# Half selection in the sync engine's read-back of attention output blocks from DRAM scratch

A Trainium2 kernel in raw Bass, reviewed for correctness before it was run.

## The reference

~~~python
import numpy as np
import jax
import jax.numpy as jnp
def _softmax(x, axis=-1):
    return jax.nn.softmax(x, axis=axis)
def _gelu(x):
    return jax.nn.gelu(x, approximate=True)
def _silu(x):
    return jax.nn.silu(x)
def _sigmoid(x):
    return jax.nn.sigmoid(x)
def _layernorm(x, axis=-1, eps=1e-05):
    m = jnp.mean(x, axis=axis, keepdims=True)
    v = jnp.var(x, axis=axis, keepdims=True)
    return (x - m) / jnp.sqrt(v + eps)
def _scatter_add(tgt, idx, src, axis=0):
    return tgt.at[idx].add(src)
def _segment_sum(src, seg, n):
    return jax.ops.segment_sum(src, seg, n)
kernel_name = 'mk_adj_preln_d1_adj_r2_2ffb13'
def setup_inputs(seed: int=0):
    np.random.seed(seed)
    _w = jnp.asarray
    def _rec_inputs():
        import jax
        import jax.numpy as jnp
        _gk = jax.random.key(seed)
        x = -0.0001538 + 1 * jax.random.normal(jax.random.fold_in(_gk, 1), (64, 128, 384), jnp.float32)
        _a = jax.random.bernoulli(jax.random.fold_in(_gk, 2), 0.125, (64, 128, 128))
        _af = _a.astype(jnp.float32)
        _af = _af * jax.random.uniform(jax.random.fold_in(_gk, 3), (64, 128, 128), jnp.float32, 0.05, 0.999992)
        adj = _af
        return (x, adj)
    x, adj = _rec_inputs()
    def _L0_gnn_setup():
        import jax, jax.numpy as jnp
        import numpy as np
        B, N, D, H = (8, 512, 384, 12)
        HD = D // H
        def _split_heads(x):
            b, n, _ = x.shape
            return x.reshape(b, n, H, HD).transpose(0, 2, 1, 3)
        key = jax.random.key(seed)
        ks = jax.random.split(key, 10)
        input_graph = jax.random.normal(ks[0], (B, N, D), dtype=jnp.float32)
        u = jax.random.uniform(ks[1], (B, N, N), dtype=jnp.float32)
        keep = jax.random.uniform(ks[2], (B, N, N)) < 0.15
        adj = jnp.where(keep, u, 0.0)
        s = 1.0 / np.sqrt(D)
        Wq = jax.random.normal(ks[3], (D, D), dtype=jnp.float32) * s
        bq = jnp.zeros((D,), dtype=jnp.float32)
        Wk = jax.random.normal(ks[4], (D, D), dtype=jnp.float32) * s
        bk = jnp.zeros((D,), dtype=jnp.float32)
        Wv = jax.random.normal(ks[5], (D, D), dtype=jnp.float32) * s
        bv = jnp.zeros((D,), dtype=jnp.float32)
        beta = jnp.asarray(0.1, dtype=jnp.float32)
        return {'input_graph': input_graph, 'adj': adj, 'Wq': Wq, 'bq': bq, 'Wk': Wk, 'bk': bk, 'Wv': Wv, 'bv': bv, 'beta': beta}
    _L0_gnn_all = _L0_gnn_setup()
    _L0_gnn_in = {k: v for k, v in _L0_gnn_all.items() if k in ('Wq', 'bq', 'Wk', 'bk', 'Wv', 'bv', 'beta')}
    del _L0_gnn_all
    return {'x': x, 'adj': adj, 'L0_gnn_Wq': _L0_gnn_in['Wq'], 'L0_gnn_bq': _L0_gnn_in['bq'], 'L0_gnn_Wk': _L0_gnn_in['Wk'], 'L0_gnn_bk': _L0_gnn_in['bk'], 'L0_gnn_Wv': _L0_gnn_in['Wv'], 'L0_gnn_bv': _L0_gnn_in['bv'], 'L0_gnn_beta': _L0_gnn_in['beta']}
def reference(x, adj, L0_gnn_Wq, L0_gnn_bq, L0_gnn_Wk, L0_gnn_bk, L0_gnn_Wv, L0_gnn_bv, L0_gnn_beta):
    import jax
    import jax.numpy as jnp
    def _L0_gnn_ref(input_graph, adj, Wq, bq, Wk, bk, Wv, bv, beta):
        import jax, jax.numpy as jnp
        import numpy as np
        B, N, D, H = (8, 512, 384, 12)
        HD = D // H
        def _split_heads(x):
            b, n, _ = x.shape
            return x.reshape(b, n, H, HD).transpose(0, 2, 1, 3)
        q = _split_heads(input_graph @ Wq + bq)
        k = _split_heads(input_graph @ Wk + bk)
        v = _split_heads(input_graph @ Wv + bv)
        scores = jnp.einsum('bhqd,bhkd->bhqk', q, k) / jnp.sqrt(jnp.asarray(HD, input_graph.dtype))
        adj_e = adj[:, None, :, :]
        scores = scores + beta * adj_e
        scores = jnp.where(adj_e > 0, scores, jnp.asarray(-9000000000000000.0, scores.dtype))
        probs = jax.nn.softmax(scores, axis=-1)
        out = jnp.einsum('bhqk,bhkd->bhqd', probs, v)
        return out.transpose(0, 2, 1, 3).reshape(input_graph.shape[0], input_graph.shape[1], D)
    h = jnp.maximum(_layernorm(x, axis=-1), 0.0)
    x = x + _L0_gnn_ref(h, adj, L0_gnn_Wq, L0_gnn_bq, L0_gnn_Wk, L0_gnn_bk, L0_gnn_Wv, L0_gnn_bv, L0_gnn_beta)
    return x
_drawn_inputs = setup_inputs
def setup_inputs(seed=0):
    import zlib
    import numpy as np
    out = dict(_drawn_inputs(seed))
    spreads = {'L0_gnn_bq': (0.0, 0.8), 'L0_gnn_bk': (0.0, 0.8), 'L0_gnn_bv': (0.0, 0.1)}
    factors = {}
    for name, (base, spread) in spreads.items():
        noise = np.random.default_rng([zlib.crc32(name.encode()), seed]).standard_normal(out[name].shape)
        drawn = base * np.exp(spread * noise) if base else spread * noise
        out[name] = jnp.asarray(drawn.astype(out[name].dtype))
    for name, factor in factors.items():
        out[name] = (out[name] * factor).astype(out[name].dtype)
    return out
~~~

## The kernel before

This version produced NaN or inf:

~~~text
NonfiniteError: out_rows has 24576 nan elements, 100%
~~~

Parts that the change does not touch are left out, as marked.

~~~python
from contextlib import ExitStack
import concourse.bass as bass
from concourse import mybir
F32 = mybir.dt.float32
F32R = mybir.dt.float32r
ALU = mybir.AluOpType
ACT = mybir.ActivationFunctionType
HEADS = 12
GROUP = 4
EPS = 1e-5
MASKED = -9.0e15
LARGEST = 3.4028234663852886e38
TURN = -1.0
MASK_ORDER = [1, 0, 2, 3]
RING = 8
LOADS = [[0], [1, 2], [3], []]
READS = [[0, 1], [2, 3], [0, 1], [2, 3]]
QK_UNITS = 6
STRETCH_1 = [[(0, 0, 7)], [(1, 4, 9), (2, 0, 2)], [(3, 0, 7)], [(4, 5, 9), (5, 0, 3)]]
STRETCH_2 = [[(0, 7, 9), (1, 0, 4)], [(2, 2, 9)], [(3, 7, 9), (4, 0, 5)], [(5, 3, 9)]]
STORE_0 = [[], [], [2], []]
STORE_1 = [[], [1], [], [4]]
STORE_Q = [[], [], [], [5]]
STORE_2 = [[0], [], [3], []]
WARM = [8, 2, 2, 3, 7]
SPLIT_ORDER = [0, 1, 2, 3, 4, 6, 5, 7, 8]
def gnn_attention(nc, x, adj, wq, bq, wk, bk, wv, bv, beta, out):
    B, N, D = x.shape
    HD = D // HEADS
    P = 128
    KC = D // P
    HC = P // HD
    NG = B // GROUP
    SCALE = float(HD) ** -0.5
    assert N == P and D % P == 0 and P % HD == 0 and KC == 3 and HC == 4 and NG == 16
    FIRST_LOOP, LAST_LOOP = 2, NG - 5
    FIRST_F = B - GROUP - 2
    x_v = x.rearrange("(g s) t d -> t g s d", s=GROUP)
    adj_v = adj.rearrange("(g s) q k -> q g s k", s=GROUP)
    with ExitStack() as ctx:
        def sb(name, shape, dt=F32):
            return ctx.enter_context(nc.sbuf_tensor(name, shape, dt))
        def pb(name, shape):
            return ctx.enter_context(nc.psum_tensor(name, shape, F32))
        def sem(name):
            return ctx.enter_context(nc.semaphore(name))
# ... lines 47 to 64 left out
        RUN = 2 * KC * HD
        xhat_blocks = sb("xhat_blocks", [P, 2 * HC * RUN])
        xhat_rows = nc.dram_tensor("xhat_rows", [2, P, HC * RUN], F32, kind="Internal").ap()
# ... lines 68 to 76 left out
        FOUR = HC * HD
        probs_blocks = sb("probs_blocks", [P, HC * FOUR])
        probs_rows = nc.dram_tensor("probs_rows", [2, P, HC * FOUR], F32, kind="Internal").ap()
# ... lines 80 to 83 left out
        rinv = sb("rinv", [P, GROUP, HEADS])
        probsT = sb("probsT", [P, KC, HC * N])
        outT = sb("outT", [P, D])
        SIX = 2 * KC * HD
        out_blocks = sb("out_blocks", [P, HC * SIX])
        out_rows = nc.dram_tensor("out_rows", [2, P, HC * SIX], F32, kind="Internal").ap()
        later = w_raw.rearrange("p k n -> p (k n)")
        out_moved = later[:, 0:2 * HC * SIX].rearrange("p (i n) -> p i n", i=2)
        y = later[:, 2 * HC * SIX:2 * HC * SIX + GROUP * D].rearrange("p (i n) -> p i n", i=GROUP)
        S_ps = pb("S_ps", [P, HC, 512])
        PT_ps = pb("PT_ps", [P, 2, 512])
        G_ps = pb("G_ps", [P, 2, 512])
        v_ps = S_ps[:, 1, 0:D]
        outT_ps = PT_ps[:, 1, 0:D]
        out_ps = PT_ps[:, 1, 0:D]
        w_loaded, const_loaded = [sem(f"w_loaded{c}") for c in range(3)], sem("const_loaded")
        ident_zeroed, ident_ready = sem("ident_zeroed"), sem("ident_ready")
        consts_set = sem("consts_set")
        w_first = sem("w_first")
        w_hi_ready, w_lo_dve, w_lo_pool = sem("w_hi_ready"), sem("w_lo_dve"), sem("w_lo_pool")
        bq_ready, beta_ready = sem("bq_ready"), sem("beta_ready")
        x_first = [sem(f"x_first{i}") for i in range(GROUP + 1)]
        x_loaded = [sem(f"x_loaded{i}") for i in range(2)]
        adj_loaded = [sem(f"adj_loaded{i}") for i in range(2)]
        bn6_ready, stats_ready, eps_added, rstd_ready = sem("bn6_ready"), sem("stats_ready"), sem("eps_added"), sem("rstd_ready")
        xhat_ready, hT_in_psum = sem("xhat_ready"), sem("hT_in_psum")
        rows_written = [sem(f"rows_written{i}") for i in range(2)]
        blocks_moved, hT_ready = [sem(f"blocks_moved{i}") for i in range(2)], sem("hT_ready")
        h_hi_stored, h_lo_stored = sem("h_hi_stored"), sem("h_lo_stored")
        qk_in_psum = sem("qk_in_psum")
        qk_stored = sem("qk_stored")
        mask_ready, bias_ready = sem("mask_ready"), sem("bias_ready")
        v_in_psum, v_stored = sem("v_in_psum"), sem("v_stored")
        scores_in_psum, mask_begun = sem("scores_in_psum"), sem("mask_begun")
        masked_one, masked_two, masked = sem("masked_one"), sem("masked_two"), sem("masked")
        probs_ready = [sem(f"probs_ready{m}") for m in range(KC)]
        probs_rows_written, probs_blocks_moved = sem("probs_rows_written"), [sem(f"probs_blocks_moved{i}") for i in range(2)]
        pT_in_psum = [sem(f"pT_in_psum{m}") for m in range(KC)]
        pT_stored = [sem(f"pT_stored{m}") for m in range(KC)]
        pv_done, outT_stored, out_in_psum = sem("pv_done"), sem("outT_stored"), sem("out_in_psum")
        out_rows_written, out_blocks_moved = sem("out_rows_written"), [sem(f"out_blocks_moved{i}") for i in range(2)]
        rinv_ready, normalised, y_ready = sem("rinv_ready"), sem("normalised"), sem("y_ready")
        third_pv, third_outT, third_out = sem("third_pv"), [sem(f"third_outT{m}") for m in range(KC)], sem("third_out")
        third_normalised, third_ready = sem("third_normalised"), sem("third_ready")
        out_written = [sem(f"out_written{i}") for i in range(GROUP)]
        class Slot:
            def __init__(self, i, off, s):
                self.i, self.off, self.s = i, off, s
                self.static = isinstance(i, int)
                n = 2 * i + off if self.static else FIRST_LOOP
                self.X = n < FIRST_LOOP
                self.M = FIRST_LOOP <= n <= NG - 2
                self.T = self.X or self.M
                self.P = 0 <= n <= NG - 1
                self.A = 1 <= n <= NG
                self.E = 0 <= 4 * (n - 1) + s - 1 < B
                self.O = 0 <= 4 * (n - 1) + s - 2 < B
                self.F = self.static and n >= NG
                self.L = self.O and not self.E
                self.R = self.E and not self.F
                self.Q = self.A and self.P and not (n == NG - 1 and s == GROUP - 1)
                self.W = self.O and not self.F
                first_f = n == NG and s == 0
                self.pairs_before = 4 * (n - 1) + s - 2 > 0
                self.moved = [2] * (not self.F and 4 * (n - 1) + s - 4 >= 0) + [2, 1] * first_f
                self.turned = [0] * (self.F and self.O and not self.L)
                self.between = self.A or s == GROUP - 1
                self.closing = self.P and s == GROUP - 1
                self.par = off % 2
                self.t = self.count(1)
                self.a = self.count(-1)
                self.e = self.a - 1
                self.o = self.a - 2
                if self.static and not self.T:
                    self.t = B
                self.norms, self.stats = [self.count(2)], [self.count(2) + 1]
                if self.static:
                    if n == -1:
                        self.norms, self.stats = [], [GROUP] if s == GROUP - 1 else []
                    elif n == 0:
                        self.norms, self.stats = [self.t], [self.t + 1] + [12] * (s == GROUP - 1)
                    elif n == 1:
                        self.norms, self.stats = [8 + s, 12 + s], [9 + s, 13 + s] if s < GROUP - 1 else [16]
                    self.norms, self.stats = [q for q in self.norms if q < B], [q for q in self.stats if q < B]
            def count(self, d):
                return 8 * self.i + (4 * (self.off + d) + self.s)
            def groups(self, d):
                return 2 * self.i + (self.off + d)
            def pairs(self, d):
                return self.i + ((self.off + d) // 2 + 1)
            def units(self, u):
                return 12 * self.i + (QK_UNITS * self.off + u)
            def moved_before(self):
                return 4 * self.i + (2 * (self.off - 1) + (self.s - 1) // 2)
            def ring(self, d, s):
                half, low = (self.off + d) // 2, (self.off + d) % 2
                return ((self.i + half) % (RING // 2)) * (2 * GROUP * D) + (low * GROUP + s) * D
            def written(self, d):
                return 2 * self.i + (self.off - 1 + (self.s - 2 - d) // GROUP)
            def pairs_written(self):
                return 4 * self.i + (2 * (self.off - 1) + (self.s - 2) // 2)
            def place(self, q):
                if self.static:
                    return q % (2 * GROUP), q % (RING * GROUP) * D
                if q is self.norms[0]:
                    return self.par * GROUP + self.s, self.ring(2, self.s)
                s = self.s + 1
                return (self.par * GROUP + s) % (2 * GROUP), self.ring(2, s) if s < GROUP else self.ring(3, 0)
        def order(q):
            if isinstance(q, int) and 2 <= q // GROUP <= 3:
                return 2 * GROUP + 2 * (q % GROUP) + q // GROUP - 2
            return q
        def outT_last(m):
            return S_ps[:, m, 0:N]
        def pT_bank(z, m):
            if z.F:
                return (PT_ps[:, 0, :], G_ps[:, 0, :], G_ps[:, 1, :])[m]
            return PT_ps[:, m - 1, :]
        def transposed(z, m):
            return z.e + 1 - (B - GROUP - 1 if m == 0 else 0)
        def loads(g):
            return 64 * (g // 2) if g % 2 == 0 else 64 * (g // 2) + 16
        def started(count):
            return not isinstance(count, int) or count > 0
        def blocks_of(tile, s):
            pair = tile[:, s // 2 * HC * RUN:(s // 2 + 1) * HC * RUN]
            return pair.rearrange("p (c s k e) -> p s c k e", c=HC, s=2, k=KC)[:, s % 2, :, :, :]
        def hT_bank(z):
            return S_ps[:, 0 if z.A else z.s, 0:D]
        def hT_of(z):
            return hT[:, z.s % 2, :] if z.M else hT_bank(z)
        def all_slots(body):
            for n in range(-1, NG + 1):
                for s in range(GROUP):
                    body(Slot(n // 2, n % 2, s))
            for s in range(2):
                body(Slot((NG + 1) // 2, (NG + 1) % 2, s))
        def slots(eng, body):
            for n in range(-1, FIRST_LOOP):
                for s in range(GROUP):
                    body(Slot(n // 2, n % 2, s))
            with eng.Fori(FIRST_LOOP // 2, (LAST_LOOP + 1) // 2) as i:
                for off in range(2):
                    for s in range(GROUP):
                        body(Slot(i, off, s))
            for n in range(LAST_LOOP + 1, NG + 1):
                for s in range(GROUP):
                    body(Slot(n // 2, n % 2, s))
            for s in range(2):
                body(Slot((NG + 1) // 2, (NG + 1) % 2, s))
        block = ctx.enter_context(nc.Block())
        @block.sync
        def _(sp):
            def load_first(q):
                sp.dma_start(x_ring[:, q * D:(q + 1) * D], x[q, :, :]).then_inc(x_first[q], 16)
            def load_weights(c, w, first, last, landed):
                sp.dma_start(w_raw[:, :, c * D + first:c * D + last], w.rearrange("(k p) n -> p k n", p=P)[:, :, first:last]).then_inc(landed, 16)
            for q in range(GROUP):
                load_first(q)
            load_weights(0, wq, 0, P, w_first)
            load_weights(0, wq, P, D, w_loaded[0])
            load_first(GROUP)
            with nc.allow_non_contiguous_dma(reason="bias columns, once"):
                sp.dma_start(bq_raw[:, :], bq.rearrange("(m p) -> p m", p=P)).then_inc(const_loaded, 16)
                sp.dma_start(bk_col[:, :], bk.rearrange("(m p) -> p m", p=P)).then_inc(const_loaded, 16)
            sp.dma_start(bv_rows[:, :], bv.rearrange("(a n) -> a n", a=1).broadcast_to([P, D])).then_inc(const_loaded, 16)
            sp.dma_start(beta_col[:, :], beta.rearrange("(a n) -> a n", a=1).broadcast_to([P, 1])).then_inc(const_loaded, 16)
            load_weights(1, wk, 0, D, w_loaded[1])
            sp.dma_start(x_ring[:, (GROUP + 1) * D:2 * GROUP * D].rearrange("p (s d) -> p s d", s=GROUP - 1), x_v[:, 1, 1:, :]).then_inc(x_loaded[1], 16)
            load_weights(2, wv, 0, D, w_loaded[2])
            def write_rows(pair):
                sp.dma_start(xhat_rows[pair, :, :], xhat_blocks[:, pair * HC * RUN:(pair + 1) * HC * RUN]).then_inc(rows_written[pair], 16)
            def read_blocks(pair, columns):
                at = pair * HC * RUN
                for c in columns:
                    came = xhat_rows[pair, :, c * RUN:(c + 1) * RUN].rearrange("(r p) n -> p r n", r=HC)
                    goes = xhat_moved[c * HD:(c + 1) * HD, at:at + HC * RUN].rearrange("p (r n) -> p r n", r=HC)
                    sp.dma_start(goes, came).then_inc(blocks_moved[pair], 16)
            def load_ahead(z):
                if z.T and z.s == 1:
                    if started(z.groups(0)):
                        sp.wait_ge(bias_ready, z.count(0) - 1)
                    sp.dma_start(adj_in[(z.par + 1) % 2][:, :, :],
                                 adj_v[:, bass.ds(z.groups(1), 1), :, :].rearrange("q g s k -> q (g s) k")).then_inc(adj_loaded[(z.par + 1) % 2], 16)
                if not (z.static and z.groups(3) >= NG):
                    if z.s == 0:
                        sp.wait_ge(stats_ready, z.count(1) + 2)
                    for q in LOADS[z.s]:
                        sp.dma_start(x_ring[:, bass.ds(z.ring(3, q), D)],
                                     x_v[:, bass.ds(z.groups(3), 1), q, :].rearrange("t g d -> t (g d)")).then_inc(x_loaded[(z.par + 1) % 2], 16)
            def slot(z):
                if z.R:
                    sp.wait_ge(probs_rows_written, 16 * (z.e + 1))
                    for c in range(HC):
                        came = probs_rows[(z.s - 1) % 2, :, c * FOUR:(c + 1) * FOUR].rearrange("(r p) n -> p r n", r=HC)
                        goes = probs_moved[c * HD:(c + 1) * HD, (z.s - 1) % 2, :].rearrange("p (r n) -> p r n", r=HC)
                        sp.dma_start(goes, came).then_inc(probs_blocks_moved[(z.s - 1) % 2], 16)
                if z.W and z.s % 2 == 0 and z.pairs_before or z.F and z.s == 0:
                    sp.wait_ge(out_rows_written, 16 * z.pairs_written())
                    for b in range(HC):
                        came = out_rows[1 - z.s // 2, :, b * SIX:(b + 1) * SIX].rearrange("(j p) n -> p j n", j=HC)
                        goes = out_moved[b * HD:(b + 1) * HD, 1 - z.s // 2, :].rearrange("p (j n) -> p j n", j=HC)
                        sp.dma_start(goes, came).then_inc(out_blocks_moved[1 - z.s // 2], 16)
                load_ahead(z)
                xhat_here = not (z.static and not 1 <= z.groups(0) <= NG - 3)
                if xhat_here and z.s == 2:
                    sp.wait_ge(rows_written[0], 16 * z.groups(0))
                if xhat_here and z.s >= 2:
                    read_blocks(0, READS[z.s])
                if z.M and z.s == 0:
                    sp.wait_ge(rows_written[1], 16 * z.groups(-1))
                if z.M and z.s < 2:
                    read_blocks(1, READS[z.s])
                if xhat_here and z.s % 2 == 1:
                    sp.wait_ge(xhat_ready, order(z.count(2)) + 1)
                    write_rows(z.s // 2)
                if z.W and z.s % 2 == 1:
                    sp.wait_ge(outT_stored, z.o + 1)
                    sp.dma_start(out_rows[1 - z.s // 2, :, :], out_blocks[:, :]).then_inc(out_rows_written, 16)
                if z.Q:
                    sp.wait_ge(probs_ready[0], z.a + 1)
                    sp.dma_start(probs_rows[z.s % 2, :, :], probs_blocks[:, :]).then_inc(probs_rows_written, 16)
                for d in z.moved + z.turned:
                    sp.wait_ge(y_ready, z.o + 1 - d)
                    place = (z.s - 2 - d) % GROUP
                    sp.dma_start(out[bass.ds(z.o - d, 1), :, :].rearrange("b t d -> t (b d)"), y[:, place, :]).then_inc(out_written[place], 16)
                if z.L:
                    for m in range(KC):
                        sp.wait_ge(third_ready, m + 1)
                        sp.dma_start(out[z.o, :, m * P:(m + 1) * P], y[:, GROUP - 1, m * P:(m + 1) * P]).then_inc(out_written[GROUP - 1], 16)
            slots(sp, slot)
            for place in range(GROUP):
                sp.wait_ge(out_written[place], 16 * (NG if place < GROUP - 1 else NG + KC - 1))
        @block.gpsimd
        def _(pool):
            nc.gpsimd.memset(minus_half[:, :], -0.5).then_inc(consts_set, 1)
            nc.gpsimd.memset(eps_col[:, :], EPS).then_inc(consts_set, 1)
            nc.gpsimd.memset(ident[:, :], 0.0).then_inc(ident_zeroed, 1)
            pool.wait_ge(ident_zeroed, 1)
            nc.gpsimd.affine_select(out=ident[:, :], in_=ident[:, :], compare_op=ALU.not_equal, fill=1.0, base=0,
                                    pattern=[[-1, P]], channel_multiplier=1).then_inc(ident_ready, 1)
            pool.wait_ge(consts_set, 2)
            def deviation(q, s):
                pool.wait_ge(stats_ready, order(q) + 1)
                nc.gpsimd.tensor_tensor(var_eps[:, s:s + 1], meanvar[:, s, 1:2], eps_col[:, :], ALU.add).then_inc(eps_added, 1)
                pool.wait_ge(eps_added, order(q) + 1)
                if not isinstance(q, int):
                    pool.wait_ge(xhat_ready, q - 3)
                elif q >= 2 * GROUP:
                    pool.wait_ge(xhat_ready, order(q - 2 * GROUP) + 1)
                nc.gpsimd.tensor_tensor(rstd[:, s:s + 1], var_eps[:, s:s + 1], minus_half[:, :], ALU.pow).then_inc(rstd_ready, 1)
            def weights_low(part):
                pool.wait_ge(w_hi_ready, SPLIT_ORDER.index(part) + 1)
                ws = slice(part * P, (part + 1) * P)
                nc.gpsimd.tensor_tensor(w_lo[:, :, ws], w_raw[:, :, ws], w_hi[:, :, ws].bitcast(F32), ALU.subtract).then_inc(w_lo_pool, 1)
            def slot(z):
                if z.static and z.T and not z.P and z.s == 0:
                    for s in range(GROUP):
                        deviation(s, s)
                    pool.wait_ge(w_lo_dve, 1)
                    weights_low(1)
                    weights_low(2)
                if z.static and z.P and z.groups(0) == 0 and z.s < GROUP - 1:
                    pool.wait_ge(xhat_ready, z.t + 1)
                    weights_low(KC + z.s)
                for d in z.moved + z.turned:
                    back = z.s - 2 - d
                    at = z.ring(-1, back) if back >= 0 else z.ring(-2, GROUP + back)
                    pool.wait_ge(normalised, z.o + 1 - d)
                    place = back % GROUP
                    nc.gpsimd.tensor_tensor(y[:, place, :], y[:, place, :], x_ring[:, bass.ds(at, D)], ALU.add).then_inc(y_ready, 1)
                for q in z.stats:
                    deviation(q, z.place(q)[0])
            slots(pool, slot)
        @block.scalar
        def _(act):
            split = iter(SPLIT_ORDER)
            def weights_high():
                part = next(split)
                act.wait_ge(w_loaded[part // KC] if part else w_first, 16)
                ws = slice(part * P, (part + 1) * P)
                nc.scalar.copy(w_hi[:, :, ws], w_raw[:, :, ws]).then_inc(w_hi_ready, 1)
            weights_high()
            def exponentials(z, m):
                e = (z.s - 1) % 2
                if m == 0:
                    act.wait_ge(masked, z.e + 1)
                    if started(z.e - 1):
                        act.wait_ge(rinv_ready, z.e - 1)
                for j in range(HC):
                    p = probs[:, e, j, m, :]
                    last = nc.scalar.activation(p, p, ACT.Exp, bias=negmax[:, e, j * KC + m:j * KC + m + 1], scale=TURN,
                                                accum_out=rowsum[:, e, m * HC + j:m * HC + j + 1])
                last.then_inc(probs_ready[m], 1)
            def exponentials_ahead(z):
                act.wait_ge(masked, z.a + 1)
                if started(z.a - 1):
                    act.wait_ge(rinv_ready, z.a - 1)
                if started(z.a):
                    act.wait_ge(probs_rows_written, 16 * z.a)
                a = z.s % 2
                blocks = probs_blocks.rearrange("p (c j e) -> p j c e", c=HC, j=HC)
                for j in range(HC):
                    last = nc.scalar.activation(blocks[:, j, :, :], probs[:, a, j, 0, :].rearrange("p (c e) -> p c e", c=HC), ACT.Exp,
                                                bias=negmax[:, a, j * KC:j * KC + 1], scale=TURN, accum_out=rowsum[:, a, j:j + 1])
                last.then_inc(probs_ready[0], 1)
            def store_probsT(z, m):
                act.wait_ge(pT_in_psum[m], transposed(z, m))
                if (z.F or m == 1) and started(z.e):
                    act.wait_ge(pv_done, z.e)
                nc.scalar.copy(probsT[:, m, :], pT_bank(z, m)).then_inc(pT_stored[m], 1)
            def store_qk(z, u):
                act.wait_ge(qk_in_psum, z.units(u + 1))
                if started(z.count(-1) - z.s):
                    act.wait_ge(scores_in_psum, z.count(-1) - z.s)
                if u < KC:
                    nc.scalar.activation(qk[z.par][:, u, :], G_ps[:, u % 2, :], ACT.Identity, bias=bq_scaled[:, u:u + 1],
                                         scale=TURN * SCALE).then_inc(qk_stored, 1)
                else:
                    nc.scalar.activation(qk[z.par][:, u, :], G_ps[:, u % 2, :], ACT.Identity,
                                         bias=bk_col[:, u - KC:u - KC + 1]).then_inc(qk_stored, 1)
            def high_part(z):
                if z.M:
                    act.wait_ge(hT_ready, z.t - 11)
                else:
                    act.wait_ge(hT_in_psum, z.t + 1)
                if z.A:
                    act.wait_ge(v_in_psum, z.a + 1)
                nc.scalar.activation(h_hi[(z.par + 1) % 2][:, :, z.s * N:(z.s + 1) * N],
                                     hT_of(z).rearrange("p (k t) -> p k t", k=KC), ACT.Relu).then_inc(h_hi_stored, 1)
            def slot(z):
                if z.L:
                    act.wait_ge(third_pv, KC)
                    nc.scalar.copy(outT[:, (KC - 1) * N:], outT_last(KC - 1)).then_inc(third_outT[KC - 1], 1)
                if z.T and not z.P:
                    high_part(z)
                if z.E:
                    if z.F:
                        exponentials(z, 0)
                    exponentials(z, 1)
                    if z.F and z.A:
                        store_probsT(z, 0)
                if z.P:
                    for u in STORE_0[z.s]:
                        store_qk(z, u)
                if z.E:
                    exponentials(z, 2)
                    if z.F and not z.A:
                        store_probsT(z, 2)
                if z.P:
                    for u in STORE_1[z.s]:
                        store_qk(z, u)
                if z.Q:
                    exponentials_ahead(z)
                if z.M:
                    high_part(z)
                if z.P:
                    for u in STORE_Q[z.s]:
                        store_qk(z, u)
                if z.E and not z.F:
                    store_probsT(z, 1)
                if z.X and z.P and z.between:
                    high_part(z)
                if z.E and not z.F:
                    store_probsT(z, 2)
                if z.P:
                    for u in STORE_2[z.s]:
                        store_qk(z, u)
                if z.X and z.P and not z.between:
                    high_part(z)
                if z.static and z.T and not z.P and z.s == 1:
                    weights_high()
                if z.static and z.T and not z.P and z.s == GROUP - 1:
                    weights_high()
                    act.wait_ge(const_loaded, 64)
                    nc.scalar.mul(bq_scaled[:, :], bq_raw[:, :], TURN * SCALE).then_inc(bq_ready, 1)
                    act.wait_ge(bq_ready, 1)
                    weights_high()
                if z.static and z.P and z.groups(0) == 0 and z.s < GROUP - 1:
                    weights_high()
                    if z.s < 2:
                        weights_high()
            slots(act, slot)
        @block.vector
        def _(dve):
            def weights_low(part):
                dve.wait_ge(w_hi_ready, SPLIT_ORDER.index(part) + 1)
                ws = slice(part * P, (part + 1) * P)
                nc.vector.tensor_tensor(w_lo[:, :, ws], w_raw[:, :, ws], w_hi[:, :, ws].bitcast(F32), ALU.subtract).then_inc(w_lo_dve, 1)
            def moments(q, at, s):
                nc.vector.bn_stats(bn6[:, s, :], x_ring[:, bass.ds(at, D)]).then_inc(bn6_ready, 1)
            def statistics(q, s):
                dve.wait_ge(bn6_ready, 1).then_inc(bn6_ready, -1)
                nc.vector.bn_aggr(meanvar[:, s, :], bn6[:, s, :]).then_inc(stats_ready, 1)
            def normalise(z, q):
                s, at = z.place(q)
                dve.wait_ge(rstd_ready, order(q) + 1)
                if z.X and q >= GROUP:
                    dve.wait_ge(hT_in_psum, q - 3)
                if isinstance(q, int) and q < 3 * GROUP:
                    goes, came = xhat[:, s % GROUP, :], x_ring[:, bass.ds(at, D)]
                else:
                    goes, came = blocks_of(xhat_blocks, s % GROUP), x_ring[:, bass.ds(at, D)].rearrange("p (k c e) -> p c k e", k=KC, c=HC)
                nc.vector.tensor_scalar(goes, came, meanvar[:, s, 0:1],
                                        rstd[:, s:s + 1], ALU.subtract, ALU.mult).then_inc(xhat_ready, 1)
            def transpose_blocks(z):
# ... lines 490 to 540 left out
            def quotient(z, d):
# ... lines 542 to 544 left out
                if d in z.moved:
                    half = back // 2 % 2
                    dve.wait_ge(out_blocks_moved[half], 16 * HC * (z.written(d) + 1))
                    came = out_moved[:, half, :].rearrange("p (j s n) -> p s j n", j=HC, s=2)[:, z.s % 2 ^ d % 2, :, :].rearrange("p j (m d) -> p j m d", m=KC)
                else:
                    dve.wait_ge(out_in_psum, z.o - FIRST_F + 1)
                    came = out_ps.rearrange("p (j m d) -> p j m d", j=HC, m=KC)
                if started(z.written(d)):
                    dve.wait_ge(out_written[place], 16 * z.written(d))
                nc.vector.tensor_tensor(y[:, place, :].rearrange("p (j m d) -> p j m d", j=HC, m=KC), came,
                                        rinv[:, place, :].rearrange("p (j m) -> p j m", m=KC).unsqueeze(3).broadcast_to([P, HC, KC, HD]),
                                        ALU.mult).then_inc(normalised, 1)
            def add_bv(z):
# ... lines 558 to 571 left out
            def last_output(z):
# ... lines 573 to 580 left out
                for m in range(KC):
                    cols, hs = slice(m * P, (m + 1) * P), slice(m * HC, (m + 1) * HC)
                    dve.wait_ge(third_out, m + 1)
                    nc.vector.tensor_tensor(y[:, GROUP - 1, cols].rearrange("p (h d) -> p h d", d=HD), outT_last(m).rearrange("p (h d) -> p h d", d=HD),
                                            rinv[:, GROUP - 1, hs].unsqueeze(2).broadcast_to([P, HC, HD]), ALU.mult).then_inc(third_normalised, 1)
                    dve.wait_ge(third_normalised, m + 1)
                    nc.vector.tensor_tensor(y[:, GROUP - 1, cols], y[:, GROUP - 1, cols], x_last[:, cols], ALU.add).then_inc(third_ready, 1)
# ... lines 588 to 665 left out
        def _(pe):
# ... lines 667 to 685 left out
            def scores(z):
# ... lines 687 to 695 left out
                for m in range(KC):
                    for j in range(HC):
                        rs = slice(j * HD, (j + 1) * HD)
                        last = nc.tensor.matmul(S_ps[:, j, m * N:(m + 1) * N], qk_a[rs, m, ts], qk_a[rs, KC + m, ts],
                                                start=True, stop=True, tile_position=(j * HD, 0))
                last.then_inc(scores_in_psum, 1)
            def probs_times_v(z):
# ... lines 703 to 707 left out
                for m in range(KC):
                    for j in range(HC):
                        h = j * KC + m if z.W else m * HC + j
                        last = nc.tensor.matmul(outT_ps[j * HD:(j + 1) * HD, m * N:(m + 1) * N], v[:, z.s % 2, h * HD:(h + 1) * HD],
                                                probsT[:, h // HC, h % HC * N:(h % HC + 1) * N], start=True, stop=True, tile_position=(0, j * HD))
                last.then_inc(pv_done, 1)
            def transpose_probs(z, m):
# ... lines 715 to 751 left out
            def last_output(z):
                pe.wait_ge(v_stored, z.o + 1)
                pe.wait_ge(normalised, z.o)
                for m in range(KC):
                    pe.wait_ge(pT_stored[m], z.o + 1)
                    for j in range(HC):
                        h = m * HC + j
                        last = nc.tensor.matmul(outT_last(m)[j * HD:(j + 1) * HD, :], v[:, z.s % 2, h * HD:(h + 1) * HD],
                                                probsT[:, m, j * N:(j + 1) * N], start=True, stop=True, tile_position=(0, j * HD))
                    last.then_inc(third_pv, 1)
                for m in range(KC):
# ... lines 763 to 808 left out
_INS = ['x', 'adj', 'L0_gnn_Wq', 'L0_gnn_bq', 'L0_gnn_Wk', 'L0_gnn_bk', 'L0_gnn_Wv', 'L0_gnn_bv', 'L0_gnn_beta']
def kernel(**inputs):
# ... lines 811 to 816 left out
    for name in _INS:
# ... lines 818 to 821 left out
        args.append(nc.dram_tensor(f"in_{name}_dram", a.shape, _mybir.dt.from_np(a.dtype), kind="ExternalInput").ap())
    out = nc.dram_tensor("out_0_dram", inputs["x"].shape, _mybir.dt.from_np(_np.dtype("float32")), kind="ExternalOutput").ap()
# ... lines 824 to 827 left out
~~~

## The change

Each pair of attention outputs is block-transposed on chip, written to one half of `out_rows` in DRAM, and read back into `out_moved` with its blocks moved to the right partitions. The change selects the half, the destination and the completion semaphore of the read-back with `z.s // 2`, so that slots 0 and 1 of a group work on half 0 and slots 2 and 3 on half 1. This should make the read-back fetch the pair just written and signal the semaphore that the vector engine's `quotient` waits for.

~~~diff
--- before.py
+++ after.py
@@ -280,11 +280,11 @@
                         sp.dma_start(goes, came).then_inc(probs_blocks_moved[(z.s - 1) % 2], 16)
                 if z.W and z.s % 2 == 0 and z.pairs_before or z.F and z.s == 0:
                     sp.wait_ge(out_rows_written, 16 * z.pairs_written())
                     for b in range(HC):
-                        came = out_rows[1 - z.s // 2, :, b * SIX:(b + 1) * SIX].rearrange("(j p) n -> p j n", j=HC)
-                        goes = out_moved[b * HD:(b + 1) * HD, 1 - z.s // 2, :].rearrange("p (j n) -> p j n", j=HC)
-                        sp.dma_start(goes, came).then_inc(out_blocks_moved[1 - z.s // 2], 16)
+                        came = out_rows[z.s // 2, :, b * SIX:(b + 1) * SIX].rearrange("(j p) n -> p j n", j=HC)
+                        goes = out_moved[b * HD:(b + 1) * HD, z.s // 2, :].rearrange("p (j n) -> p j n", j=HC)
+                        sp.dma_start(goes, came).then_inc(out_blocks_moved[z.s // 2], 16)
                 load_ahead(z)
                 xhat_here = not (z.static and not 1 <= z.groups(0) <= NG - 3)
                 if xhat_here and z.s == 2:
                     sp.wait_ge(rows_written[0], 16 * z.groups(0))
~~~

## The check

The check is the build for the chip, then a run in the instruction-level simulator with its race detector on. The run must end, and the outputs must be finite and agree with the reference within bounds. The ways it can end:

A. it passes
B. a data race: two accesses to the same memory (SBUF, PSUM or DRAM) that nothing orders, a PSUM bank conflict among them
C. a semaphore race: a wait that different increments can meet, or an increment or clear that is not ordered with a wait and can change what the wait sees
D. deadlock or hang: instructions wait on each other for ever, whether the build finds the cycle, the simulator stops, or the run times out
E. NaN or inf turns up in an output or on the way
F. wrong values: finite, but they differ from the reference by more than the check allows
G. a read of memory that was never written or still holds another tile's data, or an access out of bounds
H. the build refuses the kernel: no space, an operand or instruction that the hardware rules do not allow, or a check of the builder such as low-precision accumulation
I. the chip stops the program with an error

## The review, before the run

Notation: group step `n`, slot `s`, `o = 4(n-1)+s-2`. The sync program, the `Slot` class and `slots` are shown whole. Parts of the vector and tensor programs are not.

**Half index, steady state.** The write is `out_rows[1 - z.s // 2, :, :]` at odd `s`.
- At `s = 3` of step n-1, `o = 4(n-2)+1`, so items 0 and 1 of group n-2 go to half 0. The read at `s = 0` of step n now takes half 0.
- At `s = 1` of step n, items 2 and 3 go to half 1. The read at `s = 2` takes half 1.
- The old index read half 1 at n=2, s=0, before any write to it. One such read is 128 x 192 = 24576 elements, which matches the reported NaN count. That fault is closed.

**Consumer.** In `quotient`, `half = back // 2 % 2`. Taking the hidden `back` to be `z.s - 2 - d`, as in the pool code, d=2 gives 0,0,1,1 for s=0..3. This agrees with the new `out_moved` half and semaphore. `written(2)` is n-2, so the wait is 64(n-1). The four reads of 16 per half, starting at n=2, give exactly that.

**Reuse of `out_rows` and `out_moved`.** Sync waits `y_ready` for item `o-2` in every slot. That follows `normalised`, which follows the vector engine's wait on `out_blocks_moved`. Each half is therefore read and consumed before sync issues its next overwrite. No race is visible, and no later increment can satisfy an earlier wait.

**Layout.** `(j p) n -> p j n` gives [32, 4, 192] on both sides. Columns `(j s m d)` match the `y` view, with head `j*KC+m`. Safe.

**Aliasing.** `out_moved` uses columns 0..1535 and `y` columns 1536..3071 of the 3456 columns of `w_raw`. First use is at n=2, after the weight splits that the projections depend on. This looks safe, though some of the waits are hidden.

**`y` places.** The wait on `out_written[place]` for `16 * z.written(d)` equals the earlier outputs of that place. Safe.

**Count of `out_rows_written`, whole run.** The only visible increment is under `if z.W and z.s % 2 == 1`, with `W = O and not F`.
- n=1 writes only at s=3, because s=1 has o=-1.
- n=2..15 write at s=1 and s=3, which is 28 writes.
- From n=16 on, `F` holds and there are none.

The total is 29 writes, so the final value is 464.

**Waits in the tail.** The read's guard is `z.W and z.s % 2 == 0 and z.pairs_before or z.F and z.s == 0`.
- At n=16, s=0 (`Slot(8, 0, 0)`), `pairs_written` = 32 + (-2 - 1) = 29. The wait is 464 and is met. This read feeds items 56 and 57, the `[2, 1]` of `first_f`. `out_blocks_moved[0]` reaches 15 x 64 = 960, which is what the quotient needs.
- `slots` also runs `Slot((NG + 1) // 2, (NG + 1) % 2, s)` for s=0 and 1, which is n=17. `F` is `n >= NG`, so it holds, and s=0 satisfies the second clause again. Here `pairs_written` = 32 + (0 - 1) = 31, so sync waits for 496.

The semaphore stops at 464, because items 58..63 take the PSUM path through `turned` and `last_output` and never reach `out_rows`. No engine can supply the missing 32. Sync stops there, before storing items 62 and 63 and before its closing `out_written` waits. `first_f` requires `n == NG`, but it is a local of `__init__` and this guard does not use it. The earlier run stopped on NaN at n=2 and never got this far.

**What could fail earlier.** The vector code that fills `out_blocks` is hidden. A missing wait on the previous row write there would show as a race first. The visible ordering is careful, so this is unlikely. Operand rules and build are unchanged in kind.

**Least trusted place.** `or z.F and z.s == 0`, taken together with the extra n=17 slots.

Chances: A 3%, B 5%, C 1%, D 85%, E 2%, F 2%, G 1%, H 0.5%, I 0.5%.

Forecast: D

## The result

The version deadlocked.

~~~text
DeadlockException: Deadlock detected!
simulate(): machine quiescent with 5 timeline(s) still parked — deadlock:
  core 0 I-7185: parked on SemWait { wait: SyncWait { sync_type: semaphore, id: 97, ant_name: Some("barrier_Pool_Activation_PE_DVE_SP_release"), wait_mode: sem_ge_imm, wait_value: Some(1), wait_reg: None }, receive_overhead_ns: 4 }
  core 0 I-7187: parked on SemWait { wait: SyncWait { sync_type: semaphore, id: 97, ant_name: Some("barrier_Pool_Activation_PE_DVE_SP_release"), wait_mode: sem_ge_imm, wait_value: Some(1), wait_reg: None }, receive_overhead_ns: 12 }
  core 0 I-7189: parked on SemWait { wait: SyncWait { sync_type: semaphore, id: 97, ant_name: Some("barrier_Pool_Activation_PE_DVE_SP_release"), wait_mode: sem_ge_imm, wait_value: Some(1), wait_reg: None }, receive_overhead_ns: 11 }
  core 0 I-7193: parked on SemWait { wait: SyncWait { sync_type: semaphore, id: 96, ant_name: Some("barrier_Pool_Activation_PE_DVE_SP_gather"), wait_mode: sem_ge_imm, wait_value: Some(4), wait_reg: None }, receive_overhead_ns: 8 }
  core 0 I-744: parked on SemWait { wait: SyncWait { sync_type: semaphore, id: 161, ant_name: Some("out_rows_written"), wait_mode: sem_ge_imm, wait_value: Some(496), wait_reg: None }, receive_overhead_ns: 0 }
  The program has branches, so an instruction said to be still to come may never run.
  Core 0: SP is stuck at I-744 (DMACopy, kernel.py:286): out_rows_written (Sem161) is 464 and must be >= 496. Everything found on this core that adds to it has run; SP I-723 (DMACopy, kernel.py:302) is the last in program order.
  Core 0: DVE is stuck at I-7189 (EventSemaphore, just after kernel.py:587): barrier_Pool_Activation_PE_DVE_SP_release (Sem97) is 0 and must be >= 1. PL I-7194 (EventSemaphore) would add 4, but comes 1 instruction after I-7193, where PL is stuck.
  Core 0: PL is stuck at I-7193 (EventSemaphore, just after kernel.py:354): barrier_Pool_Activation_PE_DVE_SP_gather (Sem96) is 3 and must be >= 4. SP I-7190 (Drain) would add 1, but comes 11 instructions after I-744, where SP is stuck.
  Core 0: PE is stuck at I-7187 (EventSemaphore, just after kernel.py:764): barrier_Pool_Activation_PE_DVE_SP_release (Sem97) is 0 and must be >= 1. PL I-7194 (EventSemaphore) would add 4, but comes 1 instruction after I-7193, where PL is stuck.
  Core 0: ACT is stuck at I-7185 (EventSemaphore, just after kernel.py:417): barrier_Pool_Activation_PE_DVE_SP_release (Sem97) is 0 and must be >= 1. PL I-7194 (EventSemaphore) would add 4, but comes 1 instruction after I-7193, where PL is stuck.
~~~

## The repair

A later version passed the same check. Against the failing version:

~~~diff
--- before.py
+++ after.py
@@ -139,18 +139,19 @@
                 self.E = 0 <= 4 * (n - 1) + s - 1 < B
                 self.O = 0 <= 4 * (n - 1) + s - 2 < B
                 self.F = self.static and n >= NG
                 self.L = self.O and not self.E
                 self.R = self.E and not self.F
                 self.Q = self.A and self.P and not (n == NG - 1 and s == GROUP - 1)
                 self.W = self.O and not self.F
                 first_f = n == NG and s == 0
                 self.pairs_before = 4 * (n - 1) + s - 2 > 0
+                self.first_f = first_f
                 self.moved = [2] * (not self.F and 4 * (n - 1) + s - 4 >= 0) + [2, 1] * first_f
                 self.turned = [0] * (self.F and self.O and not self.L)
                 self.between = self.A or s == GROUP - 1
                 self.closing = self.P and s == GROUP - 1
                 self.par = off % 2
                 self.t = self.count(1)
                 self.a = self.count(-1)
                 self.e = self.a - 1
                 self.o = self.a - 2
@@ -272,19 +273,19 @@
                         sp.dma_start(x_ring[:, bass.ds(z.ring(3, q), D)],
                                      x_v[:, bass.ds(z.groups(3), 1), q, :].rearrange("t g d -> t (g d)")).then_inc(x_loaded[(z.par + 1) % 2], 16)
             def slot(z):
                 if z.R:
                     sp.wait_ge(probs_rows_written, 16 * (z.e + 1))
                     for c in range(HC):
                         came = probs_rows[(z.s - 1) % 2, :, c * FOUR:(c + 1) * FOUR].rearrange("(r p) n -> p r n", r=HC)
                         goes = probs_moved[c * HD:(c + 1) * HD, (z.s - 1) % 2, :].rearrange("p (r n) -> p r n", r=HC)
                         sp.dma_start(goes, came).then_inc(probs_blocks_moved[(z.s - 1) % 2], 16)
-                if z.W and z.s % 2 == 0 and z.pairs_before or z.F and z.s == 0:
+                if z.W and z.s % 2 == 0 and z.pairs_before or z.first_f:
                     sp.wait_ge(out_rows_written, 16 * z.pairs_written())
                     for b in range(HC):
                         came = out_rows[z.s // 2, :, b * SIX:(b + 1) * SIX].rearrange("(j p) n -> p j n", j=HC)
                         goes = out_moved[b * HD:(b + 1) * HD, z.s // 2, :].rearrange("p (j n) -> p j n", j=HC)
                         sp.dma_start(goes, came).then_inc(out_blocks_moved[z.s // 2], 16)
                 load_ahead(z)
                 xhat_here = not (z.static and not 1 <= z.groups(0) <= NG - 3)
                 if xhat_here and z.s == 2:
                     sp.wait_ge(rows_written[0], 16 * z.groups(0))
~~~

## Which parts matter

Each of these was run through the same check:

- only the part of the repair at lines 148 to 148 (from `self.moved = [2] * (not self.F and 4 * (n - 1) + s - 4 >= 0) + [2, 1] `) of the failing version: deadlocked, as before

## Why

The fault is the second clause of the read-back guard: `if z.W and z.s % 2 == 0 and z.pairs_before or z.F and z.s == 0:`. The author needs one extra read after the steady state, at n=16, s=0. The clause is true in two slots, because `self.F = self.static and n >= NG` also holds for n=17. `slots` ends with `body(Slot((NG + 1) // 2, (NG + 1) % 2, s))` for s=0 and s=1.

Supply: the one statement that raises `out_rows_written` is the row write under `if z.W and z.s % 2 == 1:`. With `self.W = self.O and not self.F` it runs once at n=1 (s=3) and twice in each step n=2 to n=15. That is 1 + 28 = 29 writes of 16, or 464. The last is at n=15, s=3.

Demand, from `4 * self.i + (2 * (self.off - 1) + (self.s - 2) // 2)`:
- n=16, s=0 is `Slot(8, 0, 0)`: 32 + (-2 - 1) = 29, so the wait is 464 and is met.
- n=17, s=0 is `Slot(8, 1, 0)`: 32 + (0 - 1) = 31, so the wait is 496.

Both increment and wait belong to SP's own program. The last increment comes first, and the read that waits for 496 comes after it. No other engine raises this semaphore. This is not a cycle: SP waits for two writes that are never issued. The tool says the same: "out_rows_written (Sem161) is 464 and must be >= 496", with SP I-723 at kernel.py:302, the row write, as the last that adds to it.

The other four lines follow from that. ACT, PE and DVE have reached the closing barrier, so the gather semaphore is 3. Pool needs 4, and SP's Drain lies behind I-744. Pool cannot release the others. In SP's code the stuck read precedes the stores through `z.turned` and `z.L`. Items 62 (n=17, s=0) and 63 (n=17, s=1) are therefore never sent to `out`.

The guard clause was already there before the change. Using `z.s // 2` put the read on the half that had been written. The earlier NaN report of 24576 elements is the size of one 128 x 192 block read. With that gone, the run reached the tail.

The repair replaces the clause by `z.first_f`, which is true only for n == NG and s == 0. The n=17 read disappears. This is a cure and does not merely silence the check. That read has no producer, since `W` is false from n=16 on. It also has no consumer, since `moved` is empty at n=17. Items 58 to 63 go through `turned` and `last_output`.

The added line `self.first_f = first_f` only exposes the flag. It was run alone and deadlocked as before. The guard line alone was not run; by the code, `Slot` would then have no such attribute. Both lines are needed together, and the guard line is the one that removes the hang.

The evidence does not show whether the read at n=17 would have harmed any data had its wait been lower (not run).

## On a chip

It would very likely hang a chip too: the wait for 496 has no matching increments anywhere in the program, so SP would stop before storing items 62 and 63 and the run would end in an execution timeout. This rests on the count in the code and on the Trainium skill's page "Debugging Trainium Hangs", which lists unsatisfiable semaphore waits among the causes of hangs. No chip run is shown.

## The review in hindsight

The forecast was right, and so was the cause. The deciding step was to total one semaphore over the whole run, "The total is 29 writes, so the final value is 464", and then to evaluate `pairs_written` for each slot that passes the guard, including the extra slots at n=17: "`pairs_written` = 32 + (0 - 1) = 31, so sync waits for 496". The tool printed both numbers. The review also saw that `first_f` states the intended condition and that the guard does not use it, which is what the repair does.

One statement is too broad: "Sync waits `y_ready` for item `o-2` in every slot". The code gives `[2]` only where `not self.F and 4 * (n - 1) + s - 4 >= 0`, and `[2, 1]` at n=16, s=0, so n=1 and the slots from n=16, s=1 on have no such wait. It did no harm here. The one row write at n=1 has no earlier read to protect, and no row is written from n=16 on.

## What to carry to other kernels

When an unrolled pipeline has a tail, list every slot in which each guard is true and compare the largest wait value with the sum of all increments over the whole run. A flag such as "n at or past the end" holds in every tail step, so a one-off action needs a condition that names its single slot. When a change removes an early failure, check the later trips that the earlier run never reached, including lines the change does not touch.
